# A change to a kernel

A Trainium2 kernel in Tile. Each change is traced through the code before it is run; then its result is given, and at the end why.

## The kernel

This version passes the check below.

~~~python
from contextlib import ExitStack
import concourse.bass as bass
import concourse.tile as tile
from concourse import mybir
from concourse.masks import make_identity
from concourse._compat import with_exitstack
F32 = mybir.dt.float32
AF = mybir.ActivationFunctionType
ALU = mybir.AluOpType
AX = mybir.AxisListType
PSUM = bass.MemoryType.PSUM
P = 128
LN_EPS = 1e-5
BIG = 1e30
NEG = 1e10
def row_bcast(src, n, offset=0):
    return bass.AP(tensor=src.tensor, offset=src.offset + offset, ap=[[0, P], [1, n]])
def load_rows(nc, dst, src, rows):
    cut = rows - rows % 16
    if cut:
        nc.sync.dma_start(dst[:cut], src[:cut])
    if cut < rows:
        nc.sync.dma_start(dst[cut:rows], src[cut:rows])
@with_exitstack
def gat_then_gated_gnn(
    ctx: ExitStack,
    tc: tile.TileContext,
    x: bass.AP,
    xT: bass.AP,
    adj: bass.AP,
    adjT: bass.AP,
    W0: bass.AP,
    b0: bass.AP,
    a_self: bass.AP,
    a_neigh: bass.AP,
    W_sa: bass.AP,
    a_sa: bass.AP,
    W_g: bass.AP,
    b_g: bass.AP,
    Wa: bass.AP,
    ba: bass.AP,
    Wb: bass.AP,
    bb: bass.AP,
    out: bass.AP,
):
    nc = tc.nc
    N, F = x.shape
    H, _, FO = W0.shape
    KT = F // P
    NT = (N + P - 1) // P
    NFULL = N // P
    def rows(t):
        return min(P, N - t * P)
    def load_adjT(dst, t0, g, n0, nw):
        if rows(t0 + g - 1) == P:
            nc.sync.dma_start(
                dst[:, :g, :nw],
                adjT[t0 * P : (t0 + g) * P, n0 : n0 + nw].rearrange("(t p) n -> p t n", p=P),
            )
        else:
            assert g == 1
            load_rows(nc, dst[:, 0, :nw], adjT[t0 * P : N, n0 : n0 + nw], N - t0 * P)
    def groups(g):
        full = [(t, min(g, NFULL - t)) for t in range(0, NFULL, g)]
        return full + ([(NFULL, 1)] if NFULL < NT else [])
    const = ctx.enter_context(tc.tile_pool(name="const", bufs=1))
    ident = const.tile([P, P], F32, name="ident")
    make_identity(nc, ident)
    ones = const.tile([P, 32], F32, name="ones")
    nc.vector.memset(ones, 1.0)
    eps = const.tile([P, 1], F32, name="eps")
    nc.vector.memset(eps, LN_EPS)
    nbig = const.tile([P, 1], F32, name="nbig")
    nc.vector.memset(nbig, -BIG)
    bias0 = const.tile([P, F], F32, name="bias0")
    nc.sync.dma_start(bias0, row_bcast(b0, F))
    bias_g = const.tile([P, F], F32, name="bias_g")
    nc.sync.dma_start(bias_g, row_bcast(b_g, F))
    bias_ab = const.tile([P, 2], F32, name="bias_ab")
    nc.sync.dma_start(bias_ab[:, 0:1], row_bcast(ba, 1))
    nc.sync.dma_start(bias_ab[:, 1:2], row_bcast(bb, 1))
    ecol = const.tile([P, NT, 2 * H], F32, name="ecol")
    nc.vector.memset(ecol, 0.0)
    en02 = const.tile([P, NT, H], F32, name="en02")
    rcol = const.tile([P, NT, 2, H], F32, name="rcol")
    x1_pool = ctx.enter_context(tc.tile_pool(name="x1", bufs=1))
    x1 = x1_pool.tile([P, NT, F], F32, name="x1")
    def transpose_bcast(dst, col, nr):
        nc.tensor.transpose(dst, col.to_broadcast([nr, P]), ident[:nr, :nr])
    def normalise(pool, t0, tiles, stats):
        nt = len(tiles)
        rstd = pool.tile([P, 4], F32, tag="rstd", name=f"rstd{t0}")
        nr = min(rows(t) for t in tiles)
        if nr < P:
            nc.vector.memset(rstd, 1.0)
        for j, t in enumerate(tiles):
            if nr < P:
                nc.scalar.activation(rstd[: rows(t), j : j + 1], stats[: rows(t), j, 1:2], AF.Sqrt, bias=eps[: rows(t)])
        if nr == P:
            nc.scalar.activation(rstd[:, :nt], stats[:, :nt, 1], AF.Sqrt, bias=eps)
        nc.vector.reciprocal(rstd[:, :nt], rstd[:, :nt])
        for j, t in enumerate(tiles):
            r = rows(t)
            nc.vector.tensor_scalar(
                x1[:r, t, :], x1[:r, t, :], stats[:r, j, 0:1], rstd[:r, j : j + 1], ALU.subtract, ALU.mult
            )
    with tc.tile_pool(name="feats", bufs=1) as feats_pool:
        feats = feats_pool.tile([P, NT, F], F32, name="feats")
        with tc.tile_pool(name="p0", bufs=1) as p0, tc.tile_pool(name="p0s", bufs=2) as p0s, tc.tile_pool(
            name="p0ps", bufs=2, space=PSUM
        ) as ps0:
            w0 = p0.tile([P, KT, H, FO], F32, name="w0")
            for h in range(H):
                nc.sync.dma_start(w0[:, :, h, :], W0[h].rearrange("(k p) o -> p k o", p=P))
            v0 = p0.tile([P, KT, 2 * H], F32, name="v0")
            for s, a in enumerate((a_self, a_neigh)):
                a_row = p0s.tile([P, F], F32, tag="a_row", name=f"a_row{s}")
                nc.sync.dma_start(a_row, row_bcast(a, F))
                for k in range(KT):
                    prod = p0s.tile([P, H, FO], F32, tag="prod", name=f"prod{s}_{k}")
                    nc.vector.tensor_mul(prod, w0[:, k], a_row.rearrange("p (h o) -> p h o", h=H))
                    nc.vector.tensor_reduce(v0[:, k, s * H : (s + 1) * H], prod, AX.X, ALU.add)
            enrow = p0.tile([P, H, N], F32, name="enrow")
            CH = 2 * P
            for c0 in range(0, N, CH):
                cw = min(CH, N - c0)
                xc = p0s.tile([P, KT, CH], F32, tag="xc", name=f"xc{c0}")
                nc.sync.dma_start(xc[:, :, :cw], xT[:, c0 : c0 + cw].rearrange("(k p) n -> p k n", p=P))
                for t in range(c0 // P, (c0 + cw + P - 1) // P):
                    r, o = rows(t), t * P - c0
                    pe = ps0.tile([P, 2 * H], F32, tag="pe", name=f"pe{t}")
                    pf = ps0.tile([P, F], F32, tag="pf", name=f"pf{t}")
                    for k in range(KT):
                        lhsT = xc[:, k, o : o + r]
                        nc.tensor.matmul(pe[:r], lhsT, v0[:, k, :], start=(k == 0), stop=(k == KT - 1))
                        nc.tensor.matmul(
                            pf[:r], lhsT, w0[:, k].rearrange("p h o -> p (h o)"), start=(k == 0), stop=(k == KT - 1)
                        )
                    nc.vector.tensor_copy(ecol[:r, t, :], pe[:r])
                    nc.scalar.copy(feats[:r, t, :], pf[:r])
                    pr = ps0.tile([P, H, P], F32, tag="pr", name=f"pr{t}")
                    for h in range(H):
                        transpose_bcast(pr[:, h, :r], ecol[:r, t, H + h : H + h + 1], r)
                    nc.scalar.copy(enrow[:, :, t * P : t * P + r], pr[:, :, :r])
            NC3 = 3
            mx = p0.tile([P, NT, H, NC3], F32, name="mx")
            nc.vector.memset(mx, 0.0)
            MC = (N + NC3 - 1) // NC3
            for t in range(NT):
                r = rows(t)
                for c in range(NC3):
                    m0, mw = c * MC, min(MC, N - c * MC)
                    ar = p0s.tile([P, MC], F32, tag="ar", name=f"ar{t}_{c}", bufs=3)
                    load_rows(nc, ar[:, :mw], adj[t * P : t * P + r, m0 : m0 + mw], r)
                    nc.scalar.activation(ar[:r, :mw], ar[:r, :mw], AF.Identity, bias=nbig[:r], scale=BIG)
                    for h in range(H):
                        junk = p0s.tile([P, MC], F32, tag="junk", name=f"junk{t}_{c}_{h}", bufs=1)
                        nc.vector.tensor_tensor_reduce(
                            junk[:r, :mw], ar[:r, :mw], enrow[:r, h, m0 : m0 + mw], 1.0, -3e38,
                            ALU.add, ALU.max, mx[:r, t, h, c : c + 1],
                        )
            es = ecol[:, :, 0:H]
            cmax = p0.tile([P, NT, H], F32, name="cmax")
            nc.vector.tensor_reduce(cmax, mx, AX.X, ALU.max)
            nc.vector.tensor_add(cmax, cmax, es)
            nc.vector.scalar_tensor_tensor(cmax, cmax, 0.2, cmax, ALU.mult, ALU.max)
            nc.vector.tensor_scalar_max(cmax, cmax, -NEG)
            nc.vector.tensor_sub(rcol[:, :, 0, :], es, cmax)
            nc.vector.scalar_tensor_tensor(rcol[:, :, 1, :], es, 0.2, cmax, ALU.mult, ALU.subtract)
            nc.vector.tensor_scalar_mul(en02, ecol[:, :, H : 2 * H], 0.2)
        NB, G = 512, 4
        with tc.tile_pool(name="m0", bufs=2) as m0p, tc.tile_pool(name="m0o", bufs=1, space=PSUM) as pso, tc.tile_pool(
            name="m0t", bufs=2, space=PSUM
        ) as pst:
            for n0 in range(0, N, NB):
                nw = min(NB, N - n0)
                tiles = list(range(n0 // P, (n0 + nw + P - 1) // P))
                rr = m0p.tile([P, 2, H, NB], F32, tag="rr", name=f"rr{n0}")
                for j, t in enumerate(tiles):
                    r = rows(t)
                    for s in range(2):
                        pt = pst.tile([P, H, P], F32, tag="pt", name=f"prr{t}_{s}")
                        for h in range(H):
                            transpose_bcast(pt[:, h, :r], rcol[:r, t, s, h : h + 1], r)
                        nc.vector.tensor_copy(rr[:, s, :, j * P : j * P + r], pt[:, :, :r])
                po = [pso.tile([P, NB], F32, tag=f"po{h}", name=f"po{h}_{n0}") for h in range(H)]
                psum_e = pso.tile([P, NB], F32, tag="pse", name=f"pse_{n0}")
                for t0, g in groups(G):
                    mb = m0p.tile([P, G, NB], F32, tag="mb", name=f"mb{n0}_{t0}")
                    load_adjT(mb, t0, g, n0, nw)
                    gr = rows(t0 + g - 1)
                    nc.gpsimd.tensor_scalar(mb[:gr, :g, :nw], mb[:gr, :g, :nw], -1.0, NEG, ALU.add, ALU.mult)
                    for t in range(t0, t0 + g):
                        r = rows(t)
                        e = m0p.tile([P, H, NB], F32, tag="e", name=f"e{n0}_{t}", bufs=3)
                        for h in range(H):
                            nc.scalar.activation(
                                e[:r, h, :nw], rr[:r, 1, h, :nw], AF.Identity, bias=en02[:r, t, h : h + 1]
                            )
                            nc.vector.scalar_tensor_tensor(
                                e[:r, h, :nw], rr[:r, 0, h, :nw], ecol[:r, t, H + h : H + h + 1], e[:r, h, :nw],
                                ALU.add, ALU.max,
                            )
                        nc.vector.tensor_add(
                            e[:r, :, :nw], e[:r, :, :nw],
                            mb[:r, t - t0 : t - t0 + 1, :nw].to_broadcast([r, H, nw]),
                        )
                        nc.scalar.activation(e[:r, :, :nw], e[:r, :, :nw], AF.Exp)
                        first, last = t == 0, t == NT - 1
                        for h in range(H):
                            nc.tensor.matmul(
                                po[h][:, :nw], feats[:r, t, h * FO : (h + 1) * FO], e[:r, h, :nw],
                                start=first, stop=last,
                            )
                        for h in range(H):
                            nc.tensor.matmul(
                                psum_e[32 * h : 32 * h + 32, :nw], ones[:r], e[:r, h, :nw], start=first, stop=last
                            )
                oT = m0p.tile([P, H, NB], F32, tag="oT", name=f"oT{n0}", bufs=1)
                sT = m0p.tile([P, NB], F32, tag="sT", name=f"sT{n0}", bufs=1)
                for h in range(H):
                    (nc.scalar.copy if h % 2 else nc.vector.tensor_copy)(oT[:, h, :nw], po[h][:, :nw])
                nc.vector.tensor_copy(sT[:, :nw], psum_e[:, :nw])
                stats = m0p.tile([P, 4, 2], F32, tag="stats", name=f"stats{n0}")
                for j, t in enumerate(tiles):
                    r = rows(t)
                    xt = m0p.tile([P, F], F32, tag="xt", name=f"xt{t}")
                    load_rows(nc, xt, x[t * P : t * P + r, :], r)
                    pt = pst.tile([P, H, P], F32, tag="pt", name=f"po_t{t}")
                    for h in range(H):
                        nc.tensor.transpose(pt[:r, h, :], oT[:, h, j * P : j * P + r], ident)
                    pd = pst.tile([P, H, 32], F32, tag="pd", name=f"pd{t}", bufs=1)
                    nc.tensor.transpose(pd[:r].rearrange("p h q -> p (h q)"), sT[:, j * P : j * P + r], ident)
                    rden = m0p.tile([P, H, 1], F32, tag="rden", name=f"rden{t}")
                    nc.vector.reciprocal(rden[:r], pd[:r, :, 0:1])
                    y = x1[:r, t, :]
                    nc.vector.tensor_tensor(
                        y.rearrange("p (h o) -> p h o", h=H), pt[:r], rden[:r].to_broadcast([r, H, FO]), ALU.mult
                    )
                    nc.vector.tensor_add(y, y, bias0[:r])
                    nc.vector.scalar_tensor_tensor(y, y, 0.0, xt[:r], ALU.max, ALU.add)
                    st6 = m0p.tile([P, 6], F32, tag="st6", name=f"st6_{t}")
                    nc.vector.bn_stats(st6[:r], y)
                    nc.vector.bn_aggr(stats[:r, j, :], st6[:r])
                normalise(m0p, n0, tiles, stats)
    hg = ctx.enter_context(tc.tile_pool(name="hg", bufs=1))
    hf = hg.tile([P, NT, F], F32, name="hf")
    gf = hg.tile([P, NT, F], F32, name="gf")
    NCOL = 6
    pc = hg.tile([P, NT, NCOL], F32, name="pc")
    nc.vector.memset(pc, 0.0)
    scol = hg.tile([P, NT, 4], F32, name="scol")
    gbias = hg.tile([P, NT, 2], F32, name="gbias")
    with tc.tile_pool(name="p1", bufs=1) as p1, tc.tile_pool(name="p1s", bufs=2) as p1s, tc.tile_pool(
        name="p1ps", bufs=2, space=PSUM
    ) as ps1:
        wsa = p1.tile([P, KT, F], F32, name="wsa")
        nc.sync.dma_start(wsa, W_sa.rearrange("(k p) o -> p k o", p=P))
        wg = p1.tile([P, KT, F], F32, name="wg")
        nc.sync.dma_start(wg, W_g.rearrange("(k p) o -> p k o", p=P))
        v1 = p1.tile([P, KT, NCOL], F32, name="v1")
        for s in range(2):
            a_row = p1s.tile([P, F], F32, tag="a_row", name=f"asa_row{s}")
            nc.sync.dma_start(a_row, row_bcast(a_sa, F, s * F))
            for k in range(KT):
                prod = p1s.tile([P, F], F32, tag="prod", name=f"sprod{s}_{k}")
                nc.vector.tensor_mul(prod, wsa[:, k], a_row)
                nc.vector.tensor_reduce(v1[:, k, s : s + 1], prod, AX.X, ALU.add)
        with nc.allow_non_contiguous_dma(reason="four vectors of 512, onto partitions"):
            for i, w in enumerate((Wa, Wb)):
                for s in range(2):
                    src = w[0:1, s * F : (s + 1) * F].rearrange("o (k p) -> p (o k)", p=P)
                    nc.sync.dma_start(v1[:, :, 2 + 2 * s + i], src)
        for t in range(NT):
            r = rows(t)
            pt = ps1.tile([P, KT, P], F32, tag="pt", name=f"x1t{t}")
            for k in range(KT):
                nc.tensor.transpose(pt[:, k, :r], x1[:r, t, k * P : (k + 1) * P], ident[:r, :r])
            xt1 = p1s.tile([P, KT, P], F32, tag="xt1", name=f"xt1_{t}")
            nc.scalar.copy(xt1[:, :, :r], pt[:, :, :r])
            pcol = ps1.tile([P, NCOL], F32, tag="pcol", name=f"pcol{t}")
            ph = ps1.tile([P, F], F32, tag="ph", name=f"ph{t}")
            pg = ps1.tile([P, F], F32, tag="pg", name=f"pg{t}")
            for k in range(KT):
                first, last = k == 0, k == KT - 1
                nc.tensor.matmul(pcol[:r], xt1[:, k, :r], v1[:, k, :], start=first, stop=last)
                nc.tensor.matmul(ph[:r], xt1[:, k, :r], wsa[:, k, :], start=first, stop=last)
                nc.tensor.matmul(pg[:r], xt1[:, k, :r], wg[:, k, :], start=first, stop=last)
            nc.vector.tensor_copy(pc[:r, t, :], pcol[:r])
            nc.vector.tensor_copy(hf[:r, t, :], ph[:r])
            nc.scalar.copy(gf[:r, t, :], pg[:r])
        for i in range(2):
            nc.vector.tensor_scalar_mul(scol[:, :, 2 * i], pc[:, :, i], -1.0)
            nc.vector.tensor_scalar_mul(scol[:, :, 2 * i + 1], pc[:, :, i], -0.01)
            nc.vector.tensor_scalar_add(gbias[:, :, i], pc[:, :, 4 + i], bias_ab[:, i : i + 1])
    NJ, G = 3, 4
    NB = NJ * P
    with tc.tile_pool(name="m1", bufs=2) as m1p, tc.tile_pool(name="m1o", bufs=1, space=PSUM) as pso, tc.tile_pool(
        name="m1t", bufs=2, space=PSUM
    ) as pst:
        for n0 in range(0, N, NB):
            nw = min(NB, N - n0)
            tiles = list(range(n0 // P, (n0 + nw + P - 1) // P))
            srow = m1p.tile([P, 2, NB], F32, tag="srow", name=f"srow{n0}")
            for j, t in enumerate(tiles):
                r = rows(t)
                pt = pst.tile([P, 2, P], F32, tag="pt", name=f"psr{t}")
                for s in range(2):
                    transpose_bcast(pt[:, s, :r], scol[:r, t, s : s + 1], r)
                nc.vector.tensor_copy(srow[:, :, j * P : j * P + r], pt[:, :, :r])
            acc = m1p.tile([P, 3, NB], F32, tag="acc", name=f"acc{n0}", bufs=1)
            nc.gpsimd.memset(acc, 0.0)
            pa = [pso.tile([P, F], F32, tag=f"pa{j}", name=f"pa{j}_{n0}") for j in range(len(tiles))]
            pb = [pso.tile([P, F], F32, tag=f"pb{j}", name=f"pb{j}_{n0}") for j in range(len(tiles))]
            for t0, g in groups(G):
                at = m1p.tile([P, G, NB], F32, tag="at", name=f"at{n0}_{t0}")
                load_adjT(at, t0, g, n0, nw)
                for t in range(t0, t0 + g):
                    r = rows(t)
                    a = at[:r, t - t0, :nw]
                    e = m1p.tile([P, NB], F32, tag="e", name=f"e1_{n0}_{t}", bufs=3)
                    mb = m1p.tile([P, NB], F32, tag="mb", name=f"mb1_{n0}_{t}")
                    ev = e[:r, :nw]
                    nc.scalar.activation(ev, srow[:r, 1, :nw], AF.Identity, bias=scol[:r, t, 3:4])
                    nc.vector.scalar_tensor_tensor(ev, srow[:r, 0, :nw], scol[:r, t, 2:3], ev, ALU.add, ALU.min)
                    nc.vector.tensor_scalar(mb[:r, :nw], a, 0.0, -BIG, ALU.is_equal, ALU.mult)
                    nc.vector.tensor_add(ev, ev, mb[:r, :nw])
                    nc.scalar.activation(ev, ev, AF.Exp)
                    first, last = t == 0, t == NT - 1
                    for j, tn in enumerate(tiles):
                        c = slice(j * P, j * P + rows(tn))
                        nc.tensor.matmul(pa[j][: rows(tn)], e[:r, c], hf[:r, t, :], start=first, stop=last)
                        nc.tensor.matmul(
                            pb[j][: rows(tn)], at[:r, t - t0, c], gf[:r, t, :], start=first, stop=last
                        )
                    nc.vector.tensor_add(acc[:r, 0, :nw], acc[:r, 0, :nw], ev)
                    for i in range(2):
                        nc.vector.scalar_tensor_tensor(
                            acc[:r, 1 + i, :nw], a, pc[:r, t, 2 + i : 3 + i], acc[:r, 1 + i, :nw], ALU.mult, ALU.add
                        )
            stats = m1p.tile([P, 4, 2], F32, tag="stats", name=f"stats1_{n0}")
            for j, t in enumerate(tiles):
                r = rows(t)
                pd = pst.tile([P, 3], F32, tag="pt", name=f"pd1_{t}")
                for i in range(3):
                    nc.tensor.matmul(
                        pd[:r, i : i + 1], acc[:, i, j * P : j * P + r], ones[:, 0:1], start=True, stop=True
                    )
                gate = m1p.tile([P, 4], F32, tag="gate", name=f"gate{t}")
                for i in range(2):
                    nc.scalar.activation(
                        gate[:r, i : i + 1], pd[:r, 1 + i : 2 + i], AF.Sigmoid, bias=gbias[:r, t, i : i + 1]
                    )
                nc.vector.tensor_scalar_add(gate[:r, 2:3], pd[:r, 0:1], 1e-5)
                nc.vector.reciprocal(gate[:r, 2:3], gate[:r, 2:3])
                nc.vector.tensor_mul(gate[:r, 3:4], gate[:r, 0:1], gate[:r, 2:3])
                za = m1p.tile([P, F], F32, tag="za", name=f"za{t}")
                zb = m1p.tile([P, F], F32, tag="zb", name=f"zb{t}")
                nc.scalar.activation(za[:r], pa[j][:r], AF.Copy, scale=gate[:r, 3:4])
                nc.vector.tensor_add(zb[:r], pb[j][:r], bias_g[:r])
                nc.vector.scalar_tensor_tensor(za[:r], zb[:r], gate[:r, 1:2], za[:r], ALU.mult, ALU.add)
                nc.scalar.activation(za[:r], za[:r], AF.Sigmoid)
                y = x1[:r, t, :]
                nc.vector.tensor_add(y, y, za[:r])
                st6 = m1p.tile([P, 6], F32, tag="st6", name=f"st6b_{t}")
                nc.vector.bn_stats(st6[:r], y)
                nc.vector.bn_aggr(stats[:r, j, :], st6[:r])
            normalise(m1p, f"b{n0}", tiles, stats)
            for t in tiles:
                r = rows(t)
                nc.gpsimd.dma_start(out[t * P : t * P + r, :], x1[:r, t, :])
_INS = {
    "x": "x",
    "xT": "x",
    "adj": "adj",
    "adjT": "adj",
    "W0": "L0_gnn_W",
    "b0": "L0_gnn_b",
    "a_self": "L0_gnn_a_self",
    "a_neigh": "L0_gnn_a_neigh",
    "W_sa": "L1_gnn_W_sa",
    "a_sa": "L1_gnn_a_sa",
    "W_g": "L1_gnn_W_gcnb",
    "b_g": "L1_gnn_b_gcnb",
    "Wa": "L1_gnn_Wa",
    "ba": "L1_gnn_ba",
    "Wb": "L1_gnn_Wb",
    "bb": "L1_gnn_bb",
}
def kernel(**inputs):
    import numpy as np
    import concourse.bacc as bacc
    from concourse.bass_utils import run_bass_kernel_spmd
    nc = bacc.Bacc("TRN2", target_bir_lowering=False, num_devices=1)
    arrays, args = {}, {}
    for name, source in _INS.items():
        a = np.asarray(inputs[source])
        a = np.ascontiguousarray(a.T if name in ("xT", "adjT") else a)
        arrays[f"in_{name}"] = a
        args[name] = nc.dram_tensor(f"in_{name}", a.shape, mybir.dt.from_np(a.dtype), kind="ExternalInput").ap()
    shape = np.asarray(inputs["x"]).shape
    out = nc.dram_tensor("out_0", shape, F32, kind="ExternalOutput").ap()
    with tile.TileContext(nc) as tc:
        gat_then_gated_gnn(tc, *args.values(), out)
    return run_bass_kernel_spmd(nc, [arrays], core_ids=[0]).results[0]["out_0"]
~~~

## The check

Each version is built for the chip and then run in the instruction-level simulator with its race detector on. The run must end, and the outputs must be finite and agree with the reference within bounds. A version can fail by a data race, a semaphore race, a deadlock, NaN or inf, wrong values, a read of memory that it has not written, or a refusal by the build. The simulator fills memory that was never written with NaN and refuses most reads of bytes that still belong to an earlier tile. Tile gives a tile its slot at its first write; tiles of one tag take their slots in the order in which the code first writes them, while other ready work may be reordered; a deadlock over slots is found when the kernel is built.

## Change 1, to the kernel above

~~~diff
--- before.py
+++ after.py
@@ -11,8 +11,6 @@
 PSUM = bass.MemoryType.PSUM
 P = 128
 LN_EPS = 1e-5
-BIG = 1e30
-NEG = 1e10
 def row_bcast(src, n, offset=0):
     return bass.AP(tensor=src.tensor, offset=src.offset + offset, ap=[[0, P], [1, n]])
 def load_rows(nc, dst, src, rows):
@@ -70,8 +68,6 @@
     nc.vector.memset(ones, 1.0)
     eps = const.tile([P, 1], F32, name="eps")
     nc.vector.memset(eps, LN_EPS)
-    nbig = const.tile([P, 1], F32, name="nbig")
-    nc.vector.memset(nbig, -BIG)
     bias0 = const.tile([P, F], F32, name="bias0")
     nc.sync.dma_start(bias0, row_bcast(b0, F))
     bias_g = const.tile([P, F], F32, name="bias_g")
@@ -79,10 +75,8 @@
     bias_ab = const.tile([P, 2], F32, name="bias_ab")
     nc.sync.dma_start(bias_ab[:, 0:1], row_bcast(ba, 1))
     nc.sync.dma_start(bias_ab[:, 1:2], row_bcast(bb, 1))
-    ecol = const.tile([P, NT, 2 * H], F32, name="ecol")
-    nc.vector.memset(ecol, 0.0)
-    en02 = const.tile([P, NT, H], F32, name="en02")
-    rcol = const.tile([P, NT, 2, H], F32, name="rcol")
+    wcol = const.tile([P, NT, H], F32, name="wcol")
+    pcol0 = const.tile([P, NT, H], F32, name="pcol0")
     x1_pool = ctx.enter_context(tc.tile_pool(name="x1", bufs=1))
     x1 = x1_pool.tile([P, NT, F], F32, name="x1")
     def transpose_bcast(dst, col, nr):
@@ -106,6 +100,7 @@
             )
     with tc.tile_pool(name="feats", bufs=1) as feats_pool:
         feats = feats_pool.tile([P, NT, F], F32, name="feats")
+        qones = feats_pool.tile([P, NT, H, 32], F32, name="qones")
         with tc.tile_pool(name="p0", bufs=1) as p0, tc.tile_pool(name="p0s", bufs=2) as p0s, tc.tile_pool(
             name="p0ps", bufs=2, space=PSUM
         ) as ps0:
@@ -120,11 +115,10 @@
                     prod = p0s.tile([P, H, FO], F32, tag="prod", name=f"prod{s}_{k}")
                     nc.vector.tensor_mul(prod, w0[:, k], a_row.rearrange("p (h o) -> p h o", h=H))
                     nc.vector.tensor_reduce(v0[:, k, s * H : (s + 1) * H], prod, AX.X, ALU.add)
-            enrow = p0.tile([P, H, N], F32, name="enrow")
-            CH = 2 * P
+            CH = 4 * P
             for c0 in range(0, N, CH):
                 cw = min(CH, N - c0)
-                xc = p0s.tile([P, KT, CH], F32, tag="xc", name=f"xc{c0}")
+                xc = p0s.tile([P, KT, CH], F32, tag="xc", name=f"xc{c0}", bufs=3)
                 nc.sync.dma_start(xc[:, :, :cw], xT[:, c0 : c0 + cw].rearrange("(k p) n -> p k n", p=P))
                 for t in range(c0 // P, (c0 + cw + P - 1) // P):
                     r, o = rows(t), t * P - c0
@@ -136,38 +130,16 @@
                         nc.tensor.matmul(
                             pf[:r], lhsT, w0[:, k].rearrange("p h o -> p (h o)"), start=(k == 0), stop=(k == KT - 1)
                         )
-                    nc.vector.tensor_copy(ecol[:r, t, :], pe[:r])
-                    nc.scalar.copy(feats[:r, t, :], pf[:r])
-                    pr = ps0.tile([P, H, P], F32, tag="pr", name=f"pr{t}")
-                    for h in range(H):
-                        transpose_bcast(pr[:, h, :r], ecol[:r, t, H + h : H + h + 1], r)
-                    nc.scalar.copy(enrow[:, :, t * P : t * P + r], pr[:, :, :r])
-            NC3 = 3
-            mx = p0.tile([P, NT, H, NC3], F32, name="mx")
-            nc.vector.memset(mx, 0.0)
-            MC = (N + NC3 - 1) // NC3
-            for t in range(NT):
-                r = rows(t)
-                for c in range(NC3):
-                    m0, mw = c * MC, min(MC, N - c * MC)
-                    ar = p0s.tile([P, MC], F32, tag="ar", name=f"ar{t}_{c}", bufs=3)
-                    load_rows(nc, ar[:, :mw], adj[t * P : t * P + r, m0 : m0 + mw], r)
-                    nc.scalar.activation(ar[:r, :mw], ar[:r, :mw], AF.Identity, bias=nbig[:r], scale=BIG)
-                    for h in range(H):
-                        junk = p0s.tile([P, MC], F32, tag="junk", name=f"junk{t}_{c}_{h}", bufs=1)
-                        nc.vector.tensor_tensor_reduce(
-                            junk[:r, :mw], ar[:r, :mw], enrow[:r, h, m0 : m0 + mw], 1.0, -3e38,
-                            ALU.add, ALU.max, mx[:r, t, h, c : c + 1],
-                        )
-            es = ecol[:, :, 0:H]
-            cmax = p0.tile([P, NT, H], F32, name="cmax")
-            nc.vector.tensor_reduce(cmax, mx, AX.X, ALU.max)
-            nc.vector.tensor_add(cmax, cmax, es)
-            nc.vector.scalar_tensor_tensor(cmax, cmax, 0.2, cmax, ALU.mult, ALU.max)
-            nc.vector.tensor_scalar_max(cmax, cmax, -NEG)
-            nc.vector.tensor_sub(rcol[:, :, 0, :], es, cmax)
-            nc.vector.scalar_tensor_tensor(rcol[:, :, 1, :], es, 0.2, cmax, ALU.mult, ALU.subtract)
-            nc.vector.tensor_scalar_mul(en02, ecol[:, :, H : 2 * H], 0.2)
+                    nc.scalar.activation(wcol[:r, t, :], pe[:r, 0:H], AF.Exp, scale=-0.8)
+                    nc.scalar.activation(pcol0[:r, t, :], pe[:r, H : 2 * H], AF.Exp, scale=0.8)
+                    q = p0s.tile([P, H, 1], F32, tag="q", name=f"q{t}")
+                    nc.scalar.activation(q[:r, :, 0], pe[:r, H : 2 * H], AF.Exp, scale=0.2)
+                    nc.vector.tensor_mul(
+                        feats[:r, t, :].rearrange("p (h o) -> p h o", h=H),
+                        pf[:r].rearrange("p (h o) -> p h o", h=H),
+                        q[:r].to_broadcast([r, H, FO]),
+                    )
+                    nc.vector.tensor_copy(qones[:r, t], q[:r].to_broadcast([r, H, 32]))
         NB, G = 512, 4
         with tc.tile_pool(name="m0", bufs=2) as m0p, tc.tile_pool(name="m0o", bufs=1, space=PSUM) as pso, tc.tile_pool(
             name="m0t", bufs=2, space=PSUM
@@ -175,37 +147,26 @@
             for n0 in range(0, N, NB):
                 nw = min(NB, N - n0)
                 tiles = list(range(n0 // P, (n0 + nw + P - 1) // P))
-                rr = m0p.tile([P, 2, H, NB], F32, tag="rr", name=f"rr{n0}")
+                wr = m0p.tile([P, H, NB], F32, tag="wr", name=f"wr{n0}")
                 for j, t in enumerate(tiles):
                     r = rows(t)
-                    for s in range(2):
-                        pt = pst.tile([P, H, P], F32, tag="pt", name=f"prr{t}_{s}")
-                        for h in range(H):
-                            transpose_bcast(pt[:, h, :r], rcol[:r, t, s, h : h + 1], r)
-                        nc.vector.tensor_copy(rr[:, s, :, j * P : j * P + r], pt[:, :, :r])
+                    pt = pst.tile([P, H, P], F32, tag="pt", name=f"pwr{t}")
+                    for h in range(H):
+                        transpose_bcast(pt[:, h, :r], wcol[:r, t, h : h + 1], r)
+                    nc.scalar.copy(wr[:, :, j * P : j * P + r], pt[:, :, :r])
                 po = [pso.tile([P, NB], F32, tag=f"po{h}", name=f"po{h}_{n0}") for h in range(H)]
                 psum_e = pso.tile([P, NB], F32, tag="pse", name=f"pse_{n0}")
                 for t0, g in groups(G):
-                    mb = m0p.tile([P, G, NB], F32, tag="mb", name=f"mb{n0}_{t0}")
-                    load_adjT(mb, t0, g, n0, nw)
-                    gr = rows(t0 + g - 1)
-                    nc.gpsimd.tensor_scalar(mb[:gr, :g, :nw], mb[:gr, :g, :nw], -1.0, NEG, ALU.add, ALU.mult)
+                    at = m0p.tile([P, G, NB], F32, tag="at", name=f"at0_{n0}_{t0}")
+                    load_adjT(at, t0, g, n0, nw)
                     for t in range(t0, t0 + g):
                         r = rows(t)
                         e = m0p.tile([P, H, NB], F32, tag="e", name=f"e{n0}_{t}", bufs=3)
                         for h in range(H):
-                            nc.scalar.activation(
-                                e[:r, h, :nw], rr[:r, 1, h, :nw], AF.Identity, bias=en02[:r, t, h : h + 1]
+                            nc.vector.scalar_tensor_tensor(
+                                e[:r, h, :nw], wr[:r, h, :nw], pcol0[:r, t, h : h + 1], at[:r, t - t0, :nw],
+                                ALU.max, ALU.mult,
                             )
-                            nc.vector.scalar_tensor_tensor(
-                                e[:r, h, :nw], rr[:r, 0, h, :nw], ecol[:r, t, H + h : H + h + 1], e[:r, h, :nw],
-                                ALU.add, ALU.max,
-                            )
-                        nc.vector.tensor_add(
-                            e[:r, :, :nw], e[:r, :, :nw],
-                            mb[:r, t - t0 : t - t0 + 1, :nw].to_broadcast([r, H, nw]),
-                        )
-                        nc.scalar.activation(e[:r, :, :nw], e[:r, :, :nw], AF.Exp)
                         first, last = t == 0, t == NT - 1
                         for h in range(H):
                             nc.tensor.matmul(
@@ -214,13 +175,14 @@
                             )
                         for h in range(H):
                             nc.tensor.matmul(
-                                psum_e[32 * h : 32 * h + 32, :nw], ones[:r], e[:r, h, :nw], start=first, stop=last
+                                psum_e[32 * h : 32 * h + 32, :nw], qones[:r, t, h], e[:r, h, :nw],
+                                start=first, stop=last,
                             )
                 oT = m0p.tile([P, H, NB], F32, tag="oT", name=f"oT{n0}", bufs=1)
                 sT = m0p.tile([P, NB], F32, tag="sT", name=f"sT{n0}", bufs=1)
                 for h in range(H):
-                    (nc.scalar.copy if h % 2 else nc.vector.tensor_copy)(oT[:, h, :nw], po[h][:, :nw])
-                nc.vector.tensor_copy(sT[:, :nw], psum_e[:, :nw])
+                    nc.scalar.copy(oT[:, h, :nw], po[h][:, :nw])
+                nc.scalar.copy(sT[:, :nw], psum_e[:, :nw])
                 stats = m0p.tile([P, 4, 2], F32, tag="stats", name=f"stats{n0}")
                 for j, t in enumerate(tiles):
                     r = rows(t)
@@ -287,11 +249,12 @@
                 nc.tensor.matmul(ph[:r], xt1[:, k, :r], wsa[:, k, :], start=first, stop=last)
                 nc.tensor.matmul(pg[:r], xt1[:, k, :r], wg[:, k, :], start=first, stop=last)
             nc.vector.tensor_copy(pc[:r, t, :], pcol[:r])
-            nc.vector.tensor_copy(hf[:r, t, :], ph[:r])
+            for i, (c, f) in enumerate(((0, -0.99), (1, 0.99), (1, -1.0), (0, 0.01))):
+                nc.scalar.activation(scol[:r, t, i : i + 1], pcol[:r, c : c + 1], AF.Exp, scale=f)
+            nc.vector.tensor_scalar(hf[:r, t, :], ph[:r], scol[:r, t, 2:3], None, ALU.mult)
             nc.scalar.copy(gf[:r, t, :], pg[:r])
+        nc.vector.tensor_scalar_mul(scol[:, :, 3], scol[:, :, 3], 1e-5)
         for i in range(2):
-            nc.vector.tensor_scalar_mul(scol[:, :, 2 * i], pc[:, :, i], -1.0)
-            nc.vector.tensor_scalar_mul(scol[:, :, 2 * i + 1], pc[:, :, i], -0.01)
             nc.vector.tensor_scalar_add(gbias[:, :, i], pc[:, :, 4 + i], bias_ab[:, i : i + 1])
     NJ, G = 3, 4
     NB = NJ * P
@@ -301,13 +264,12 @@
         for n0 in range(0, N, NB):
             nw = min(NB, N - n0)
             tiles = list(range(n0 // P, (n0 + nw + P - 1) // P))
-            srow = m1p.tile([P, 2, NB], F32, tag="srow", name=f"srow{n0}")
+            srow = m1p.tile([P, NB], F32, tag="srow", name=f"srow{n0}")
             for j, t in enumerate(tiles):
                 r = rows(t)
-                pt = pst.tile([P, 2, P], F32, tag="pt", name=f"psr{t}")
-                for s in range(2):
-                    transpose_bcast(pt[:, s, :r], scol[:r, t, s : s + 1], r)
-                nc.vector.tensor_copy(srow[:, :, j * P : j * P + r], pt[:, :, :r])
+                pt = pst.tile([P, P], F32, tag="pt", name=f"psr{t}")
+                transpose_bcast(pt[:, :r], scol[:r, t, 0:1], r)
+                nc.scalar.copy(srow[:, j * P : j * P + r], pt[:, :r])
             acc = m1p.tile([P, 3, NB], F32, tag="acc", name=f"acc{n0}", bufs=1)
             nc.gpsimd.memset(acc, 0.0)
             pa = [pso.tile([P, F], F32, tag=f"pa{j}", name=f"pa{j}_{n0}") for j in range(len(tiles))]
@@ -319,13 +281,8 @@
                     r = rows(t)
                     a = at[:r, t - t0, :nw]
                     e = m1p.tile([P, NB], F32, tag="e", name=f"e1_{n0}_{t}", bufs=3)
-                    mb = m1p.tile([P, NB], F32, tag="mb", name=f"mb1_{n0}_{t}")
                     ev = e[:r, :nw]
-                    nc.scalar.activation(ev, srow[:r, 1, :nw], AF.Identity, bias=scol[:r, t, 3:4])
-                    nc.vector.scalar_tensor_tensor(ev, srow[:r, 0, :nw], scol[:r, t, 2:3], ev, ALU.add, ALU.min)
-                    nc.vector.tensor_scalar(mb[:r, :nw], a, 0.0, -BIG, ALU.is_equal, ALU.mult)
-                    nc.vector.tensor_add(ev, ev, mb[:r, :nw])
-                    nc.scalar.activation(ev, ev, AF.Exp)
+                    nc.vector.scalar_tensor_tensor(ev, srow[:r, :nw], scol[:r, t, 1:2], a, ALU.min, ALU.mult)
                     first, last = t == 0, t == NT - 1
                     for j, tn in enumerate(tiles):
                         c = slice(j * P, j * P + rows(tn))
@@ -333,10 +290,11 @@
                         nc.tensor.matmul(
                             pb[j][: rows(tn)], at[:r, t - t0, c], gf[:r, t, :], start=first, stop=last
                         )
-                    nc.vector.tensor_add(acc[:r, 0, :nw], acc[:r, 0, :nw], ev)
-                    for i in range(2):
+                    for i, (src, w) in enumerate(
+                        ((ev, scol[:r, t, 2:3]), (a, pc[:r, t, 2:3]), (a, pc[:r, t, 3:4]))
+                    ):
                         nc.vector.scalar_tensor_tensor(
-                            acc[:r, 1 + i, :nw], a, pc[:r, t, 2 + i : 3 + i], acc[:r, 1 + i, :nw], ALU.mult, ALU.add
+                            acc[:r, i, :nw], src, w, acc[:r, i, :nw], ALU.mult, ALU.add
                         )
             stats = m1p.tile([P, 4, 2], F32, tag="stats", name=f"stats1_{n0}")
             for j, t in enumerate(tiles):
@@ -351,7 +309,7 @@
                     nc.scalar.activation(
                         gate[:r, i : i + 1], pd[:r, 1 + i : 2 + i], AF.Sigmoid, bias=gbias[:r, t, i : i + 1]
                     )
-                nc.vector.tensor_scalar_add(gate[:r, 2:3], pd[:r, 0:1], 1e-5)
+                nc.vector.tensor_add(gate[:r, 2:3], pd[:r, 0:1], scol[:r, t, 3:4])
                 nc.vector.reciprocal(gate[:r, 2:3], gate[:r, 2:3])
                 nc.vector.tensor_mul(gate[:r, 3:4], gate[:r, 0:1], gate[:r, 2:3])
                 za = m1p.tile([P, F], F32, tag="za", name=f"za{t}")
~~~

### Trace

1. The hunks, in order.
- `BIG`, `NEG` and `nbig` are removed.
- `ecol` (with its memset), `en02` and `rcol` give way to `wcol` and `pcol0`, each `[P, NT, H]`.
- `qones [P, NT, H, 32]` joins `feats_pool`.
- `enrow` is removed, `CH` becomes 512, and tag `xc` gets `bufs=3`.
- The max pass (`pr`, `mx`, `ar`, `junk`, `cmax`) is removed. Three Exp activations read `pe`, tag `q` is new, `feats` is scaled by `q`, and `qones` is filled.
- `rr` becomes `wr [P, H, NB]`, with one `pt` per tile.
- `mb` becomes tag `at`; `e` comes from one `scalar_tensor_tensor`.
- `psum_e` takes `qones[:r, t, h]` as `lhsT`; the evacuations move to ScalarE.
- In p1, four Exp activations write `scol`, `hf` is scaled, and column 3 is multiplied by 1e-5.
- `srow` shrinks to `[P, NB]`; `ev` is one instruction; `acc` row 0 is weighted; the gate adds `scol[:r, t, 3:4]`.

2. Removed names. No surviving line uses `BIG`, `NEG`, `nbig`, `ecol`, `en02`, `rcol` or `enrow`. `adj` stays as an unused argument. `ones` is still written by its memset and read by the `pd1` matmuls.

3. Shapes. `w0[:, k].rearrange("p h o -> p (h o)")` fills `pf [P, F]`, and `psum_e[32 * h : 32 * h + 32]` is copied as 128 partitions, so H = 4. With "four vectors of 512", F = 512, FO = 128, KT = 4. N is not printed. The branches `nr < P` and `assert g == 1` allow a last tile with r < 128, and the memsets of `ecol`, `mx` and `pc` matter only in that case. Each read is therefore tested for both cases.

4. Layer 0 algebra. Old weight: exp(lrelu(es_n + en_m) − cmax_n), masked. For z = es + en, exp(max(z, 0.2z)) = exp(0.2z)·max(exp(0.8z), 1) = exp(es)·exp(0.2en)·max(exp(0.8en), exp(−0.8es)). The new `e` is max(`wr`, `pcol0`)·adj, with `wr` = exp(−0.8es_n) along the free axis and `pcol0` = exp(0.8en_m) per partition. The factor exp(0.2en_m) is `q`, folded into `feats` and `qones`. The factor exp(es_n) cancels between `po` and `psum_e`. This equals the old result when adj holds 0 and 1, as the old mask `(adj − 1)·NEG` presumes.

5. Can layer 0 give inf or NaN? Without `cmax`, Exp overflows in fp32 once 0.8·|score| passes about 88. A row of adj with no neighbour used to give uniform weights through `tensor_scalar_max(cmax, cmax, -NEG)`. It now gives a denominator of 0, `rden` = inf and 0·inf = NaN. The adjacency and the weight scales are not printed, so this stays a data-dependent risk.

6. Layer 0 reads. `wcol[:r, t, :]`, `pcol0[:r, t, :]`, `q[:r, :, 0]` and `qones[:r, t]` are written on rows `:r`. Their readers are `wcol[:r, t, h : h + 1]`, `pcol0[:r, t, h : h + 1]`, `q[:r]` and `qones[:r, t, h]`, all on the same rows. `wr[:, :, j * P : j * P + r]` covers columns 0..nw−1 on all partitions: j = 0 gives 0–127, and the last j ends at nw. The `tensor_mul` has one PSUM input, `pf`, and `q` is in SBUF. The SBUF inputs of the new `e` all start at partition 0. No unwritten byte is read here.

7. PSUM. p0ps now holds `pe` and `pf`, 2 × 2 = 4 banks, down from 6. m0 holds `po0..3` (4), `pse` (1), `pt` (2 KiB × 2 = 2) and `pd` (1), 8 banks as before. In m1 tag `pt` is still one padded bank per slot. Each `psum_e` head writes its own quadrant with `start=first`; the Trainium skill, page "PSUM — Partial Sum Buffer", states that groups in different quadrants of one bank are independent. In p1, `pcol` is now read by VectorE (`tensor_copy(pc…)`) and by ScalarE (four Exp). The same page counts two readers on one bank as a collision, but Tile serialises same-bank pairs of two engines within one tile, which closes it.

8. SBUF. `qones` adds NT·512 B per partition and `xc` grows from 2 × 4 KiB to 3 × 8 KiB. Against that, `enrow` (16·N B), `ar` and `junk` leave p0. In m0, `rr` at 2 × 16 KiB becomes `wr` at 2 × 8 KiB, which frees 16 KiB and covers `qones` up to NT = 32. The total cannot be formed without N.

9. Layer 1 algebra. Old weight: exp(min(−z, −0.01z)), z = s0_n + s1_m. New: `ev` = min(exp(−0.99s0), exp(0.99s1))·a, times column 2 = exp(−s1) through `hf` and `acc[:, 0]`. The first branch gives exp(−0.99s0 − s1) = exp(−z)·exp(0.01s0). The second gives exp(−0.01s1) = exp(−0.01z)·exp(0.01s0). The common factor exp(0.01s0_n) also scales the epsilon: column 3 is 1e-5·exp(0.01s0). The ratio is unchanged for binary adj, and an empty row still has a positive denominator.

10. Who writes `scol`? Before, `tensor_scalar_mul(scol[:, :, 2 * i], pc[:, :, i], …)` wrote all 128 partitions from `pc`, which `nc.vector.memset(pc, 0.0)` had filled. Now the only first writes are `nc.scalar.activation(scol[:r, t, i : i + 1], …)`, and `scol` has no memset. Inside the loops the readers `scol[:r, t, 0:1]`, `1:2`, `2:3` and `3:4` stay on written rows.

11. The new line after the loop is `nc.vector.tensor_scalar_mul(scol[:, :, 3], scol[:, :, 3], 1e-5)`. It reads all 128 partitions of every t. For t = 0 and any full tile, r = 128 and the bytes are written. For t = NT−1 with r = N − NFULL·128 < 128, partitions r..127 of column 3 were never written under the name `scol`. Pool `hg` opens after `feats_pool`, p0 and m0 have closed, so those bytes most likely belonged to `feats`, `qones` or an m0 tile. The simulator refuses such a read. No later line reads those rows. The neighbouring `gbias` line reads `pc[:, :, 4 + i]`, and the kept `pc` memset covers it.

12. Is the last tile ragged? N is not printed. The passing code memsets `ecol`, `mx`, `pc` and `rstd` exactly where a full-partition read follows `:r` writes, and `load_rows` splits at a multiple of 16. This care points strongly to N not being a multiple of 128.

13. Weighing. The algebra of both layers matches, and banks and operands hold. Ranked by what is met first: NaN in layer 0 from an empty row or overflow comes earlier in the program but depends on unseen data. The read in step 11 occurs on every schedule once N is ragged, which step 12 makes likely. The forecast is a refused read of `scol[r:128, NT−1, 3]`, bytes not written under that tile. A pass would need N to be a multiple of 128, or that read to go unrefused.

Verdict before the run: it reads memory that it has not written, or goes out of bounds (chance of passing: 17 in 100).

### Result

The version read memory that it had not written, or went out of bounds.

~~~text
RuntimeError: Attempt to read data for sbuf tensor scol_3812 (id: 416) accessed memory that's potentially conflicting with
  - e3072_23_3707 (line 164, id: 398)
~~~

## Trying a fix

Step 11 found this fault. The message's `scol_3812` (id 416) is the tile read there; `e3072_23_3707` (id 398, line 164) is the layer-0 `e` tile for n0 = 3072, t = 23, the earlier owner. The repair must write every `scol` partition first, as `pc` does.

~~~diff
--- before.py
+++ after.py
@@ -213,4 +213,5 @@
     nc.vector.memset(pc, 0.0)
     scol = hg.tile([P, NT, 4], F32, name="scol")
+    nc.vector.memset(scol, 0.0)
     gbias = hg.tile([P, NT, 2], F32, name="gbias")
     with tc.tile_pool(name="p1", bufs=1) as p1, tc.tile_pool(name="p1s", bufs=2) as p1s, tc.tile_pool(
~~~

The memset claims all bytes of `scol` before the Exp activations, and Tile orders the overlapping writes. The unused rows then hold 0, and 0 times 1e-5 stays 0. No space is added. The other full-partition reads rest on `pc`, `acc` or full writes. What remains is step 5's risk: a row without neighbours or an overflow in Exp would give NaN. Chance of passing: 82 in 100.

The patched version passed the check.

The pass confirms that no unwritten byte of `scol` is read now, and that step 5's NaN did not arise on these inputs; the patched version was not run on a chip. The patch cures the fault and gives up no part of the change. By the code, the memset removes the refused read but changes no value that reaches `out`. "The repair must write every `scol` partition first" is too strong: scaling column 3 on `:r` inside the tile loop would also close it.

## Why change 1 failed

By the check's rule, most reads of bytes that still belong to an earlier tile are refused, this one among them, even if nothing uses the result. Before the change, `tensor_scalar_mul` wrote all four columns of `scol` on every partition, from the zero-filled `pc`. By the code, only the checker objects: the stale values are scaled in place and every later read of `scol` stays on `:r` (chip not run).

The trace in hindsight. The forecast before the run was right. Steps 10 and 11 decided it and hold; the earlier owner, left open there among `feats`, `qones` or an m0 tile, proved to be an m0 tile. Step 12 rested on a guess, since N is not printed; the refusal bears out a ragged last tile. The second fault named, NaN from an empty `adj` row or Exp overflow in step 5, stays possible in the patched version and did not arise on the test's inputs. The open space total of step 8 is settled: the build accepted it.

To carry over. When a change turns a full-partition write of a tile into per-tile `[:r]` writes, check every remaining or new full-partition read of that tile against a ragged last tile, and either find the line that writes the rows beyond r under that tile's name or keep the read on `[:r]`.
